# A change to a kernel

A Trainium2 kernel in Tile for eight cores. Each change is traced through the code before it is run; then its result is given, and at the end why.

## The inputs

From the reference program:

~~~python
kernel_name = 'mk_adj_seq_d1_adj_r2_a7f8b7'
~~~

The reference program's inputs, by name, type and shape, before any split over the cores:

~~~text
x: bfloat16 [8, 1024, 256]
adj: bfloat16 [8, 1024, 1024]
L0_gnn_Wq: bfloat16 [256, 256]
L0_gnn_bq: bfloat16 [256]
L0_gnn_Wk: bfloat16 [256, 256]
L0_gnn_bk: bfloat16 [256]
L0_gnn_Wv: bfloat16 [256, 256]
L0_gnn_bv: bfloat16 [256]
L0_gnn_Wo: bfloat16 [256, 256]
L0_gnn_bo: bfloat16 [256]
L0_gnn_gamma: bfloat16 [256]
L0_gnn_beta: bfloat16 [256]
~~~

## The kernel

This version passes the check below.

~~~python
import math
import concourse.bass as bass
from concourse import mybir
from concourse.libnrt import ArmIdentity, PhysicalAddress, get_dma_mask_from_physical
from concourse.masks import make_identity
BF = mybir.dt.bfloat16
F32 = mybir.dt.float32
AF = mybir.ActivationFunctionType
OP = mybir.AluOpType
N, D, H, DK = 1024, 256, 8, 32
NT = N // 128
CH = [(0, 2), (2, 2), (4, 2), (6, 1), (7, 1)]
SCALE = 1.0 / math.sqrt(DK)
LOGICAL = [ArmIdentity(k, n=128).logical for k in range(128)]
def input_shard_spec():
    b = ("core_a", "core_b", "hbm")
    return {"x": (b, None, None), "adj": (b, None, None)}
def kernel(tc, ins, outs):
    nc = tc.nc
    x, adj, out = ins["x"][:, :, :], ins["adj"][:, :, :], outs[0][:, :, :]
    W = {k: ins["L0_gnn_W" + k][:, :] for k in "qkvo"}
    B = {k: ins["L0_gnn_b" + k][:] for k in "qkvo"}
    with (
        tc.tile_pool(name="const", bufs=1) as cp,
        tc.tile_pool(name="work", bufs=6) as wp,
        tc.tile_pool(name="small", bufs=4) as sp,
        tc.tile_pool(name="ps_s", bufs=3, space=bass.MemoryType.PSUM) as ps_s,
        tc.tile_pool(name="ps_o", bufs=1, space=bass.MemoryType.PSUM) as ps_o,
        tc.tile_pool(name="ps_m", bufs=1, space=bass.MemoryType.PSUM) as ps_m,
    ):
        ident = cp.tile([128, 128], BF, name="ident")
        make_identity(nc, ident[:])
        xr = x[0].rearrange("(p t) d -> p t d", t=NT)
        ar = adj[0].rearrange("(p t) k -> p t k", t=NT)
        xs = [cp.tile([128, 2, D], BF, name=f"xs{i}") for i in range(4)]
        wn = {k: cp.tile([128, 2, D], BF, name=f"wn_{k}") for k in "qkvo"}
        adjn = [cp.tile([128, nt, N], BF, name=f"adjn{c}") for c, (_, nt) in enumerate(CH)]
        bqk = cp.tile([4, 128], BF, name="bqk")
        bv2 = cp.tile([2, 128], BF, name="bv2")
        bo = cp.tile([1, D], BF, name="bo")
        gb = cp.tile([128, 2, D], BF, name="gb")
        def load_x(eng, i):
            eng.dma_start(xs[i][:], xr[:, 2 * i : 2 * i + 2, :])
        def load_w(eng, k):
            eng.dma_start(wn[k][:], W[k].rearrange("(a p) d -> p a d", p=128))
        def load_adj(eng, c):
            t0, nt = CH[c]
            eng.dma_start(adjn[c][:], ar[:, t0 : t0 + nt, :])
        load_x(nc.sync, 0)
        nc.scalar.dma_start(wn["k"][:, 0, :], W["k"][0:128, :])
        nc.sync.dma_start(wn["q"][:, 0, :], W["q"][0:128, :])
        nc.scalar.dma_start(bqk[0:2, :], B["q"].rearrange("(g p) -> g p", p=128))
        nc.scalar.dma_start(bqk[2:4, :], B["k"].rearrange("(g p) -> g p", p=128))
        load_x(nc.sync, 1)
        load_x(nc.sync, 2)
        load_x(nc.sync, 3)
        load_w(nc.sync, "v")
        load_adj(nc.sync, 0)
        nc.sync.dma_start(wn["k"][:, 1, :], W["k"][128:256, :])
        nc.sync.dma_start(wn["q"][:, 1, :], W["q"][128:256, :])
        load_adj(nc.sync, 1)
        load_w(nc.sync, "o")
        nc.sync.dma_start(bv2[:], B["v"].rearrange("(g p) -> g p", p=128))
        nc.sync.dma_start(bo[:], B["o"].unsqueeze(0))
        nc.sync.dma_start(gb[:, 0, :], ins["L0_gnn_gamma"][:].unsqueeze(0).to_broadcast([128, D]))
        nc.sync.dma_start(gb[:, 1, :], ins["L0_gnn_beta"][:].unsqueeze(0).to_broadcast([128, D]))
        for c in range(2, len(CH)):
            load_adj(nc.sync, c)
        one = cp.tile([128, 128], BF, name="one")
        nc.vector.memset(one[:], 1.0)
        mhalf = cp.tile([128, 2], F32, name="mhalf")
        nc.vector.memset(mhalf[:], -0.5)
        warm = sp.tile([128, 1], F32, name="warm")
        nc.scalar.activation(warm[:], mhalf[:, 0:1], AF.Exp)
        wT = {k: cp.tile([128, 2, D], BF, name=f"wT_{k}") for k in "qkvo"}
        xT = cp.tile([128, 2, N], BF, name="xT")
        qT = cp.tile([128, 2, N], BF, name="qT")
        kT = cp.tile([128, 2, N], BF, name="kT")
        v_sb = cp.tile([128, NT, H, DK + 1], BF, name="v_sb")
        nc.vector.memset(v_sb[:, :, :, DK : DK + 1], 1.0)
        adjT = [cp.tile([128, NT, nt, 128], BF, name=f"adjT{c}") for c, (_, nt) in enumerate(CH)]
        bT = cp.tile([128, 4], F32, name="bT")
        bvT = cp.tile([128, 2], BF, name="bvT")
        brow = cp.tile([1, D], BF, name="brow")
        onat = [cp.tile([128, nt, 2, 128], BF, name=f"onat{c}") for c, (_, nt) in enumerate(CH)]
        oT = [cp.tile([128, 2, nt * 128], BF, name=f"oT{c}") for c, (_, nt) in enumerate(CH)]
        ysb = [cp.tile([128, nt, D], BF, name=f"ysb{c}") for c, (_, nt) in enumerate(CH)]
        recv = [cp.tile([128, 8, nt * D], BF, name=f"recv{c}") for c, (_, nt) in enumerate(CH)]
        outv = out.rearrange("r (p t) d -> p r t d", t=NT)
        S_, V_ = nc.scalar, nc.vector
        LAST = len(CH) - 1
        fins = {}
        def ps(pool, shape, dt):
            if pool == "s":
                return ps_s.tile(shape, dt, name="s_ps", tag="s")
            if pool == "o":
                return ps_o.tile(shape, dt, name="o_ps", tag="o")
            return ps_m.tile(shape, dt, name="m_ps", tag="m")
        def evict(eng, dst, src, bias=None):
            if eng is nc.scalar:
                if bias is None:
                    nc.scalar.copy(dst, src)
                else:
                    nc.scalar.activation(dst, src, AF.Identity, bias=bias)
            elif bias is None:
                nc.vector.tensor_copy(dst, src)
            else:
                nc.vector.tensor_scalar(dst, src, bias, None, op0=OP.add)
        def w_mm(pt, k, gs):
            for a in range(2):
                for n, g in enumerate(gs):
                    nc.tensor.transpose(
                        pt[:, a, n * 128 : (n + 1) * 128], wn[k][:, g, a * 128 : (a + 1) * 128], ident[:]
                    )
        def x_mm(pt, i):
            for a in range(2):
                for j in range(2):
                    nc.tensor.transpose(
                        pt[:, a, j * 128 : (j + 1) * 128], xs[i][:, j, a * 128 : (a + 1) * 128], ident[:]
                    )
        def proj_mm(pp, k, g, i):
            for a in range(2):
                nc.tensor.matmul(
                    pp, wT[k][:, a, g * 128 : (g + 1) * 128], xT[:, a, i * 256 : (i + 1) * 256], start=(a == 0), stop=(a == 1)
                )
        def w_step(k, pool="m"):
            pt = ps(pool, [128, 2, 256], BF)
            w_mm(pt, k, [0, 1])
            return lambda: evict(V_, wT[k][:], pt[:])
        def wkq1_step():
            pt = ps("m", [128, 2, 2, 128], BF)
            w_mm(pt[:, 0], "k", [1])
            w_mm(pt[:, 1], "q", [1])
            def ev():
                evict(V_, wT["k"][:, :, 128:256], pt[:, 0])
                evict(V_, wT["q"][:, :, 128:256], pt[:, 1])
            return ev
        def p_step(k, g, pairs, pool="m"):
            pp = ps(pool, [128, len(pairs) * 256], F32)
            for n, i in enumerate(pairs):
                proj_mm(pp[:, n * 256 : (n + 1) * 256], k, g, i)
            dst = (kT if k == "k" else qT)[:, g, pairs[0] * 256 : (pairs[-1] + 1) * 256]
            col = (2 if k == "k" else 0) + g
            return lambda: evict(V_, dst, pp[:], bias=bT[:, col : col + 1])
        def v_step(i, pool="m"):
            pp = ps(pool, [128, 2, D], F32)
            for j in range(2):
                for a in range(2):
                    nc.tensor.matmul(
                        pp[:, j, :], xT[:, a, (2 * i + j) * 128 : (2 * i + j + 1) * 128], wT["v"][:, a, :],
                        start=(a == 0), stop=(a == 1),
                    )
            return lambda: evict(
                V_, v_sb[:, 2 * i : 2 * i + 2, :, 0:DK], pp[:].rearrange("p t (h d) -> p t h d", h=H)
            )
        def brow_step():
            pt = ps("m", [128, 2], BF)
            nc.tensor.transpose(pt[:], bv2[:], ident[0:2, 0:2])
            nc.vector.tensor_copy(bvT[:], pt[:])
            pb = ps("m", [1, D], F32)
            for a in range(2):
                nc.tensor.matmul(pb[:], bvT[:, a : a + 1], wT["o"][:, a, :], start=(a == 0), stop=False)
            nc.tensor.matmul(pb[:], one[0:1, 0:1], bo[:], start=False, stop=True)
            return lambda: evict(V_, brow[:], pb[:])
        def adj_step(c, hf, pool="m"):
            nt = CH[c][1]
            nj = 8 // nt
            pt = ps(pool, [128, nj, nt, 128], BF)
            src = adjn[c][:].rearrange("p t (k j) -> p t j k", j=NT)
            for j in range(nj):
                for t in range(nt):
                    nc.tensor.transpose(pt[:, j, t, :], src[:, t, hf * nj + j, :], ident[:])
            return lambda: nc.vector.tensor_scalar(
                adjT[c][:, hf * nj : hf * nj + nj, :, :], pt[:], 1e-8, None, op0=OP.max
            )
        def o_step(c, gs, pool="m"):
            nt = CH[c][1]
            pt = ps(pool, [128, len(gs), nt, 128], BF)
            for n, g in enumerate(gs):
                for t in range(nt):
                    nc.tensor.transpose(pt[:, n, t, :], onat[c][:, t, g, :], ident[:])
            return lambda: evict(
                V_, oT[c][:, gs[0] : gs[-1] + 1, :], pt[:].rearrange("p g t q -> p g (t q)")
            )
        pys = {}
        def y_res(c, pool="m"):
            t0, nt = CH[c]
            py = pys[c] = ps(pool, [128, nt, D], F32)
            for t in range(nt):
                tt = t0 + t
                nc.tensor.matmul(py[:, t, :], ident[:], xs[tt // 2][:, tt % 2, :], start=(t == 0), stop=False,
                                 skip_group_check=True)
                nc.tensor.matmul(py[:, t, :], one[0:1, 0:128], brow[:], start=False, stop=False, skip_group_check=True)
        def y_proj(c, gs):
            nt = CH[c][1]
            for t in range(nt):
                for g in gs:
                    nc.tensor.matmul(
                        pys[c][:, t, :], oT[c][:, g, t * 128 : (t + 1) * 128], wT["o"][:, g, :],
                        start=False, stop=(g == 1), skip_group_check=True,
                    )
        def y_ln(c):
            nt = CH[c][1]
            py = pys[c]
            st = sp.tile([128, nt, 6], F32, name="st")
            mv = sp.tile([128, nt, 2], F32, name="mv")
            rs = sp.tile([128, nt], F32, name="rs")
            z = sp.tile([128, nt, D], F32, name="z")
            for t in range(nt):
                nc.vector.bn_stats(st[:, t, :], py[:, t, :])
            for t in range(nt):
                nc.vector.bn_aggr(mv[:, t, :], st[:, t, :])
            nc.vector.tensor_scalar(rs[:], mv[:, :, 1], 1e-5, None, op0=OP.add)
            nc.gpsimd.tensor_tensor(rs[:], rs[:], mhalf[:, 0:nt], op=OP.pow)
            for t in range(nt):
                nc.vector.scalar_tensor_tensor(
                    z[:, t, :], py[:, t, :], mv[:, t, 0:1], gb[:, 0, :], op0=OP.subtract, op1=OP.mult
                )
            def fin():
                for t in range(nt):
                    nc.vector.scalar_tensor_tensor(
                        ysb[c][:, t, :], z[:, t, :], rs[:, t : t + 1], gb[:, 1, :], op0=OP.mult, op1=OP.add
                    )
            fins[c] = fin
        with tc.collective(
            replica_groups=[list(range(8))], shared_outs=[r[:] for r in recv], sems=len(CH)
        ) as cc:
            def exchange(c):
                t0, nt = CH[c]
                for arm in tc.SwitchCoreId([mybir.EngineType.Pool, mybir.EngineType.SP], n=128):
                    me = arm.logical % 8
                    base = int(arm) // 8 * 8
                    zero = next(PhysicalAddress.from_phys(k) for k in range(base, base + 8) if LOGICAL[k] % 8 == 0)
                    if me:
                        cc.remote_dma(
                            recv[c][:, me, :],
                            ysb[c][:].rearrange("p t d -> p (t d)"),
                            remote_sem=cc.sems[c],
                            pid=zero.pnc,
                            routing_id=zero.rid,
                            dma_engine_mask=get_dma_mask_from_physical(arm.pa.phys, zero.phys),
                        )
                    else:
                        total = sum(
                            bin(get_dma_mask_from_physical(k, zero.phys)).count("1")
                            for k in range(base, base + 8)
                            if k != zero.phys
                        )
                        if c == 0:
                            cc.wait_entry_barrier(synchronizes=[recv[0][:]])
                        cc.wait_inc(cc.sems[c], total, acquire=[recv[c][:]])
                        nc.sync.dma_start(outv[:, 0, t0 : t0 + nt, :], ysb[c][:])
                        nc.sync.dma_start(
                            outv[:, 1:8, t0 : t0 + nt, :],
                            recv[c][:, 1:8, :].rearrange("p r (t d) -> p r t d", t=nt),
                        )
            bats = []
            for c, (t0, nt) in enumerate(CH):
                for g in range(2):
                    nb = 2 * nt
                    bats += [(c, g, i, nb) for i in range(nb)]
            n = len(bats)
            sps, pes, pms, ops = {}, {}, {}, {}
            fill = [None]
            def score(b):
                c, g, i, nb = bats[b]
                t0, nt = CH[c]
                nk = NT // nb
                s = [ps("s", [128, 2, nk, nt * 128], F32) for _ in range(2)]
                for k2 in range(nk):
                    kt = i * nk + k2
                    for h in range(4):
                        r = h * DK
                        nc.tensor.matmul(
                            s[h // 2][:, h % 2, k2, :],
                            kT[r : r + DK, g, kt * 128 : (kt + 1) * 128],
                            qT[r : r + DK, g, t0 * 128 : (t0 + nt) * 128],
                            start=True,
                            stop=True,
                        )
                sps[b] = s
            def soft(b):
                pes[b] = wp.tile([128, 4, 512], BF, name="pe")
                s = sps.pop(b)
                for pr in range(2):
                    nc.scalar.activation(
                        pes[b][:, 2 * pr : 2 * pr + 2, :],
                        s[pr][:].rearrange("p h k q -> p h (k q)"),
                        AF.Exp,
                        scale=SCALE,
                    )
            def mask(b, eng, lo, hi):
                c, g, i, nb = bats[b]
                nt = CH[c][1]
                nk = NT // nb
                if b not in pms:
                    pms[b] = wp.tile([128, 4, nk, nt * 128], BF, name="pm")
                eng.tensor_tensor(
                    pms[b][:, lo:hi].rearrange("p h k q -> p h (k q)"),
                    pes[b][:, lo:hi, :],
                    adjT[c][:, i * nk : (i + 1) * nk, :, :]
                    .rearrange("p k t q -> p (k t q)")
                    .unsqueeze(1)
                    .to_broadcast([128, hi - lo, 512]),
                    op=OP.mult,
                )
            def pv(b):
                c, g, i, nb = bats[b]
                nt = CH[c][1]
                nk = NT // nb
                if i == 0:
                    full = ps("o", [128, 512], F32)
                    ops[c, g] = full[:, 0 : nt * 4 * (DK + 1)].rearrange("p (t h d) -> p t h d", t=nt, h=4)
                    fill[0] = full
                o, pm = ops[c, g], pms[b]
                for h in range(4):
                    for k2 in range(nk):
                        kt = i * nk + k2
                        for t in range(nt):
                            nc.tensor.matmul(
                                o[:, t, h, :],
                                pm[:, h, k2, t * 128 : (t + 1) * 128],
                                v_sb[:, kt, g * 4 + h, :],
                                start=(i == 0 and k2 == 0 and h == 0 and t == 0),
                                stop=(i == nb - 1 and k2 == nk - 1 and h == 3 and t == nt - 1),
                                skip_group_check=True,
                            )
                if b > 3:
                    for _ in range(5):
                        nc.tensor.matmul(
                            fill[0][:, 384:512], ident[:], ident[:], start=False, stop=False, skip_group_check=True
                        )
            def norm(b):
                c, g, i, nb = bats[b]
                nt = CH[c][1]
                if i == nb - 1:
                    o = ops[c, g]
                    rc = sp.tile([128, nt, 4, 1], F32, name="rc")
                    nc.vector.reciprocal(rc[:], o[:, :, :, DK : DK + 1])
                    nc.vector.tensor_tensor(
                        onat[c][:, :, g, :].rearrange("p t (h d) -> p t h d", h=4),
                        o[:, :, :, 0:DK],
                        rc[:].to_broadcast([128, nt, 4, DK]),
                        op=OP.mult,
                    )
            ET = mybir.EngineType
            with tc.manual_schedule(engines={ET.PE, ET.DVE, ET.Activation, ET.Pool}):
                wu = ps("m", [128, 512], F32)
                for _ in range(16):
                    nc.tensor.matmul(wu[:, 0:128], one[:], one[:], start=True, stop=True)
                wk0 = ps("s", [128, 2, 128], BF)
                w_mm(wk0, "k", [0])
                evict(V_, wT["k"][:, :, 0:128], wk0[:])
                x0 = ps("s", [128, 2, 256], BF)
                x_mm(x0, 0)
                evict(S_, xT[:, :, 0:256], x0[:])
                wq0 = ps("s", [128, 2, 128], BF)
                w_mm(wq0, "q", [0])
                evict(V_, wT["q"][:, :, 0:128], wq0[:])
                x1 = ps("o", [128, 2, 256], BF)
                x_mm(x1, 1)
                bp = ps("m", [128, 4], BF)
                nc.tensor.transpose(bp[:], bqk[:], ident[0:4, 0:4])
                nc.vector.tensor_copy(bT[:], bp[:])
                kp = ps("s", [128, 256], F32)
                proj_mm(kp[:], "k", 0, 0)
                qp = ps("s", [128, 256], F32)
                proj_mm(qp[:], "q", 0, 0)
                evict(V_, kT[:, 0, 0:256], kp[:], bias=bT[:, 2:3])
                evict(S_, qT[:, 0, 0:256], qp[:], bias=bT[:, 0:1])
                evict(V_, xT[:, :, 256:512], x1[:])
                x2 = ps("s", [128, 2, 2, 512], BF)
                x_mm(x2[:, 0, :, 0:256], 2)
                x_mm(x2[:, 0, :, 256:512], 3)
                evict(V_, xT[:, :, 512:1024], x2[:, 0, :, 0:512])
                score(0)
                p_step("k", 0, [1])()
                w_mm(x2[:, 1, :, 0:256], "v", [0, 1])
                evict(V_, wT["v"][:], x2[:, 1, :, 0:256])
                A, C = {}, {}
                A[0] = [lambda: p_step("k", 0, [2, 3], "o")]
                C[0] = [lambda: adj_step(0, 0)]
                A[1] = [lambda: v_step(0, "o"), wkq1_step]
                C[1] = [lambda: adj_step(0, 1, "o")]
                A[2] = [lambda: p_step("k", 1, [0, 1]), lambda: p_step("q", 1, [0, 1], "o")]
                C[2] = [lambda: v_step(1)]
                A[3] = [lambda: v_step(2, "o"), lambda: p_step("k", 1, [2, 3])]
                C[3] = [lambda: v_step(3, "o")]
                A[4] = [lambda: p_step("q", 0, [1])]
                A[5] = [lambda: adj_step(1, 0)]
                A[6] = [lambda: adj_step(1, 1)]
                A[7] = [lambda: w_step("o")]
                C[7] = [brow_step]
                A[8] = [lambda: p_step("q", 0, [2, 3])]
                C[8] = [lambda: p_step("q", 1, [2, 3])]
                PV = {4: [0, 1], 5: [2, 3], 6: [4]}
                nxt = 5
                for w in range(7, n + 2):
                    PV[w] = []
                    while nxt <= w - 2 and nxt < n and len(PV[w]) < 2:
                        PV[w].append(nxt)
                        nxt += 1
                def put(d, w, f):
                    d.setdefault(w, []).append(f)
                D1, D2 = {}, {}
                f = 0
                for c, (t0, nt) in enumerate(CH):
                    nb = 2 * nt
                    if c > 1:
                        put(A, f - (3 if c == LAST else 2), lambda c=c: adj_step(c, 0))
                        if nt == 2:
                            put(A, f - 1, lambda c=c: adj_step(c, 1))
                    e = f + 2 * nb + 1
                    if c < LAST - 1:
                        put(C, e + 1, lambda c=c: put(D1, e_of[c] + 2, o_step(c, [0, 1])))
                        put(C, e + 2, lambda c=c: y_res(c))
                        put(C, e + 3, lambda c=c: y_proj(c, [0, 1]))
                        put(D2, e + 4, lambda c=c: y_ln(c))
                        put(D2, e + 5, lambda c=c: (fins[c](), exchange(c)))
                    f += 2 * nb
                e_of = {}
                f = 0
                for c, (t0, nt) in enumerate(CH):
                    e_of[c] = f + 4 * nt + 1
                    f += 4 * nt
                def dmask(b):
                    if b < n - 1:
                        mask(b, nc.vector, 2 if pool2(b) else 1, 4)
                    else:
                        mask(b, nc.vector, 2, 4)
                def pool2(b):
                    return b % 2 == 1 and 4 < b < n - 3
                for w in range(n):
                    soft(w)
                    evs = [fn() for fn in A.get(w, [])]
                    for fn in D1.get(w, []):
                        fn()
                    if evs:
                        evs.pop(0)()
                    if w:
                        dmask(w - 1)
                    for e in evs:
                        e()
                    for fn in D2.get(w, []):
                        fn()
                    pvs = PV.get(w, [])
                    for b in pvs[:1]:
                        pv(b)
                        norm(b)
                    if w + 1 < n:
                        score(w + 1)
                    for fn in C.get(w, []):
                        e = fn()
                        if e:
                            e()
                    for b in pvs[1:]:
                        pv(b)
                        norm(b)
                    if w < n - 1:
                        mask(w, nc.gpsimd, 0, 2 if pool2(w) else 1)
                p, l = LAST - 1, LAST
                o_step(p, [0, 1], "s")()
                y_res(p, "s")
                y_res(l)
                y_proj(p, [0, 1])
                mask(n - 1, nc.vector, 0, 2)
                dmask(n - 2)
                pv(n - 2)
                mask(n - 1, nc.vector, 2, 4)
                o_step(l, [0], "s")()
                pv(n - 1)
                y_proj(l, [0])
                norm(n - 1)
                y_ln(p)
                o_step(l, [1], "s")()
                y_proj(l, [1])
                fins[p]()
                exchange(p)
                y_ln(l)
                fins[l]()
                exchange(l)
~~~

## The check

Each version is built for the chip and then run in the instruction-level simulator with its race detector on. The run must end, and the outputs must be finite and agree with the reference within bounds. A version can fail by a data race, a semaphore race, a deadlock, NaN or inf, wrong values, a read of memory that it has not written, or a refusal by the build. The simulator fills memory that was never written with NaN and refuses most reads of bytes that still belong to an earlier tile. Tile gives a tile its slot at its first write; tiles of one tag take their slots in the order in which the code first writes them, while other ready work may be reordered; a deadlock over slots is found when the kernel is built.

## Change 1, to the kernel above

~~~diff
--- before.py
+++ after.py
@@ -199,29 +199,20 @@
                         pys[c][:, t, :], oT[c][:, g, t * 128 : (t + 1) * 128], wT["o"][:, g, :],
                         start=False, stop=(g == 1), skip_group_check=True,
                     )
-        def y_ln(c):
-            nt = CH[c][1]
+        def y_ln(c, t):
             py = pys[c]
-            st = sp.tile([128, nt, 6], F32, name="st")
-            mv = sp.tile([128, nt, 2], F32, name="mv")
-            rs = sp.tile([128, nt], F32, name="rs")
-            z = sp.tile([128, nt, D], F32, name="z")
-            for t in range(nt):
-                nc.vector.bn_stats(st[:, t, :], py[:, t, :])
-            for t in range(nt):
-                nc.vector.bn_aggr(mv[:, t, :], st[:, t, :])
-            nc.vector.tensor_scalar(rs[:], mv[:, :, 1], 1e-5, None, op0=OP.add)
-            nc.gpsimd.tensor_tensor(rs[:], rs[:], mhalf[:, 0:nt], op=OP.pow)
-            for t in range(nt):
-                nc.vector.scalar_tensor_tensor(
-                    z[:, t, :], py[:, t, :], mv[:, t, 0:1], gb[:, 0, :], op0=OP.subtract, op1=OP.mult
-                )
-            def fin():
-                for t in range(nt):
-                    nc.vector.scalar_tensor_tensor(
-                        ysb[c][:, t, :], z[:, t, :], rs[:, t : t + 1], gb[:, 1, :], op0=OP.mult, op1=OP.add
-                    )
-            fins[c] = fin
+            st = sp.tile([128, 6], F32, name="st")
+            mv = sp.tile([128, 2], F32, name="mv")
+            rs = sp.tile([128, 1], F32, name="rs")
+            z = sp.tile([128, D], F32, name="z")
+            nc.vector.bn_stats(st[:], py[:, t, :])
+            nc.vector.bn_aggr(mv[:], st[:])
+            nc.vector.tensor_scalar(rs[:], mv[:, 1:2], 1e-5, None, op0=OP.add)
+            nc.gpsimd.tensor_tensor(rs[:], rs[:], mhalf[:, 0:1], op=OP.pow)
+            nc.vector.scalar_tensor_tensor(z[:], py[:, t, :], mv[:, 0:1], gb[:, 0, :], op0=OP.subtract, op1=OP.mult)
+            fins[c, t] = lambda: nc.vector.scalar_tensor_tensor(
+                ysb[c][:, t, :], z[:], rs[:], gb[:, 1, :], op0=OP.mult, op1=OP.add
+            )
         with tc.collective(
             replica_groups=[list(range(8))], shared_outs=[r[:] for r in recv], sems=len(CH)
         ) as cc:
@@ -325,8 +316,8 @@
                                 stop=(i == nb - 1 and k2 == nk - 1 and h == 3 and t == nt - 1),
                                 skip_group_check=True,
                             )
-                if b > 3:
-                    for _ in range(5):
+                if 3 < b < n - 2:
+                    for _ in range(4):
                         nc.tensor.matmul(
                             fill[0][:, 384:512], ident[:], ident[:], start=False, stop=False, skip_group_check=True
                         )
@@ -402,31 +393,31 @@
                         nxt += 1
                 def put(d, w, f):
                     d.setdefault(w, []).append(f)
-                D1, D2 = {}, {}
+                D1, D2, X = {}, {}, {}
                 f = 0
                 for c, (t0, nt) in enumerate(CH):
                     nb = 2 * nt
                     if c > 1:
-                        put(A, f - (3 if c == LAST else 2), lambda c=c: adj_step(c, 0))
+                        put(A, f - (3 if c == LAST else 1), lambda c=c: adj_step(c, 0))
                         if nt == 2:
-                            put(A, f - 1, lambda c=c: adj_step(c, 1))
+                            put(A, f + 1, lambda c=c: adj_step(c, 1))
                     e = f + 2 * nb + 1
                     if c < LAST - 1:
-                        put(C, e + 1, lambda c=c: put(D1, e_of[c] + 2, o_step(c, [0, 1])))
+                        put(C, e + 1, lambda c=c, e=e: put(D1, e + 2, o_step(c, [0, 1])))
                         put(C, e + 2, lambda c=c: y_res(c))
                         put(C, e + 3, lambda c=c: y_proj(c, [0, 1]))
-                        put(D2, e + 4, lambda c=c: y_ln(c))
-                        put(D2, e + 5, lambda c=c: (fins[c](), exchange(c)))
+                        put(D2, e + 4, lambda c=c: y_ln(c, 0))
+                        put(D2, e + 5, lambda c=c: fins[c, 0]())
+                        put(D2, e + 5, lambda c=c: y_ln(c, 1))
+                        put(D2, e + 6, lambda c=c: fins[c, 1]())
+                        put(X, e + 6, lambda c=c: exchange(c))
                     f += 2 * nb
-                e_of = {}
-                f = 0
-                for c, (t0, nt) in enumerate(CH):
-                    e_of[c] = f + 4 * nt + 1
-                    f += 4 * nt
+                p, l = LAST - 1, LAST
                 def dmask(b):
                     if b < n - 1:
                         mask(b, nc.vector, 2 if pool2(b) else 1, 4)
                     else:
+                        mask(b, nc.vector, 1, 2)
                         mask(b, nc.vector, 2, 4)
                 def pool2(b):
                     return b % 2 == 1 and 4 < b < n - 3
@@ -456,26 +447,26 @@
                     for b in pvs[1:]:
                         pv(b)
                         norm(b)
-                    if w < n - 1:
-                        mask(w, nc.gpsimd, 0, 2 if pool2(w) else 1)
-                p, l = LAST - 1, LAST
-                o_step(p, [0, 1], "s")()
+                    mask(w, nc.gpsimd, 0, 2 if pool2(w) else 1)
+                    for fn in X.get(w, []):
+                        fn()
+                    if w == n - 2:
+                        ev_o = o_step(p, [0, 1], "s")
+                ev_o()
                 y_res(p, "s")
                 y_res(l)
                 y_proj(p, [0, 1])
-                mask(n - 1, nc.vector, 0, 2)
-                dmask(n - 2)
                 pv(n - 2)
-                mask(n - 1, nc.vector, 2, 4)
+                dmask(n - 1)
                 o_step(l, [0], "s")()
                 pv(n - 1)
                 y_proj(l, [0])
+                y_ln(p, 0)
                 norm(n - 1)
-                y_ln(p)
                 o_step(l, [1], "s")()
                 y_proj(l, [1])
-                fins[p]()
+                y_ln(l, 0)
+                fins[p, 0]()
                 exchange(p)
-                y_ln(l)
-                fins[l]()
+                fins[l, 0]()
                 exchange(l)
~~~

### Trace

1. Hunks in order.
 - `y_ln(c, t)`: tiles `st [128,6]`, `mv [128,2]`, `rs [128,1]`, `z [128,256]` per row tile; `fins` keyed `(c, t)`.
 - `pv`: filler matmuls on `fill[0][:, 384:512]` go from 5 to 4 and stop for `b >= n - 2`.
 - Schedule: adj steps for c>1 move to `f - 1` and `f + 1` (tag "m"); `y_ln` is split over D2 slots e+4 and e+5, fins over e+5 and e+6; `exchange` goes into new dict `X` at e+6; `e_of` is removed.
 - `dmask(n-1)` gains head 1..2; Pool now masks batch n-1 too.
 - Tail: `o_step(p, [0, 1], "s")` is issued at w == n-2 and evicted after the loop; `dmask(n - 2)` and `mask(n - 1, vector, 0, 2)` are removed; order of `y_ln`/`fins` changes.

2. Numbers. nt = 2,2,2,1,1, so `2*nb` = 8,8,8,4,4; f = 0,8,16,24,28; n = 32; LAST = 4, p = 3, l = 4. For c = 0,1,2, e = f+9 = 9, 17, 25. PV gives w=4: 0,1; w=5: 2,3; w=6: 4; then pv(b) at w = b+2, up to pv(29) at w=31.

3. `y_ln`: is each operand legal and written? `bn_stats(st[:], py[:, t, :])` has 256 fp32 from one PSUM tensor; `bn_aggr` gives `mv`; `mv[:, 1:2]` is [128,1], matching `rs[:]`. Pool's pow reads `rs` and `mhalf[:, 0:1]`, both SBUF, so the Trainium skill's rule that GpSimd cannot touch PSUM holds. The z operation has one PSUM tensor input (`py`) and `gb` in SBUF, within the skill's limit of one PSUM tensor input for VectorE. The lambda closes over this call's own `z`, `rs`, `c`, `t`, so there is no late binding. Each tag has 4 slots and at most two generations wait for a fin. Footprint shrinks.

4. Are both halves of `ysb` written before exchange? For c=0: `y_ln(0,0)` at D2 13; at 14 `fins[0,0]` then `y_ln(0,1)`; at 15 `fins[0,1]`, then X 15 runs `exchange(0)`. c=1: 21, 22, 23, X 23. c=2: 29, 30, 31, X 31, and 31 is the last trip of `range(n)`, so nothing is dropped. For p and l, nt = 1, so `fins[p, 0]` and `fins[l, 0]` cover the whole tile. The names exist before use. Closed.

5. Tag "m" has one slot; does a new tile come up before the old one's last reader has been issued?
 - `o_step` at C e+1 = 10, 18, 26, evicted by D1 at 11, 19, 27; `y_res` at C 11, 19, 27; last reader of `py` is `y_ln(c,1)` at 14, 22, 30.
 - A entries from w=9: adj(2,0) at 15, adj(2,1) at 17, adj(3,0) at 23, adj(4,0) at 25.
 - Against c=0: 15 comes after 14. 17 is evicted before the o_step of 18. Against c=1: 23 comes after 22. 25 is evicted before 26. `y_res(l)` comes after 30.
 A functions run before D2 in a trip, so a collision at e+5 would have blocked; none lies there. The fins read `z`, `rs`, `gb`, not `py`. No slot cycle.

6. Is adjT ready at its readers? adj(2,0) covers k tiles 0..3, batches i=0,1 (16, 17), first read by Pool's `mask(16)` at w=16; written at w=15. adj(2,1) covers i=2,3, first read by batch 18 at w=18; its eviction is first in DVE's w=17 work after the PE transposes. c=2's g=1 batches 20..23 come later. adj(3,0) has nj = 8, whole, written at 23, read at 24. adj(4,0) at 25 against batch 28. All writers precede their readers in code, so the tracked dependency is the right one.

7. The loop variable `e` is rebound by `for e in evs` and `e = fn()`. The C lambda that needs it is `lambda c=c, e=e:`, bound at definition. It adds D1 at e+2 while trip e+1 runs, so the entry is read. `p, l` is now defined before the loop.

8. Masks of batch 31. `mask(w, nc.gpsimd, 0, 2 if pool2(w) else 1)` at w=31: 31 < 29 is false, so Pool writes head 0. `dmask(31)` writes 1..2 and 2..4. Heads 0,1,2,3 are covered before `pv(31)`. The removed `dmask(n - 2)`: does batch 30 lose heads? Loop trip w=31 calls `dmask(w - 1)` = `dmask(30)`, heads 1..4, and Pool wrote head 0 at w=30. The removed call only repeated them.

9. Early `o_step(3)` at w=30. Needs `onat[3]` for both g: batches 24..27; `pv(27)` and its norm are at w=29. Written. Slot: tag "s" has 3 slots of 4 KiB (2 banks). score(31), earlier in trip 30, takes two; the third held a score(30) tile read by `soft(30)` at the head of trip 30. In trip 31 nothing asks for "s", since `if w + 1 < n` is false. After the loop `ev_o()` reads, then `y_res(3,"s")` takes a score(31) slot freed by `soft(31)`, `o_step(4,[0])` the other, and `o_step(4,[1])` the slot `ev_o` freed. Three slots suffice with `pys[3]` still live.

10. Tail on PE: y_res(3), y_res(4), y_proj(3), pv(30), o_step(4,[0]), pv(31), y_proj(4,[0]), o_step(4,[1]), y_proj(4,[1]). `pv(30)` takes the single "o" slot after `norm(29)` at w=31. `o_step(4,[0])` reads g=0 of onat[4], from norm(29). DVE: ev_o, dmask(31), eviction, y_ln(3,0), norm(31), eviction, y_ln(4,0), fins. `y_ln(3,0)` waits on y_proj(3) only; norm(31) waits on pv(31); the second eviction waits on transposes behind norm(31). Each wait points backwards.

11. Filler: columns 384..511 lie outside `o` (264 or 132 columns) and are never read; with `start=False` they clear no bits. Fewer of them changes no value; pv(31) has its own `start` at pv(30).

12. Pool: could exchange block it in a cycle? In trip 31 Pool runs mask(31), then exchange(2), whose source comes from DVE's fins[2,1], needing the pow of w=30, earlier on Pool. Pow(3) and pow(4) come after, then exchange(3), exchange(4). If core 0's Pool holds in `wait_inc`, peers still send, since the printed nonzero arm waits on no later message of core 0. Semaphore totals and order 0..4 are unchanged; each c has its own `cc.sems[c]`. The internals of `cc` are not printed.

13. Weighing. No place yields a fault. The riskiest accesses are the "m" slot against the later `y_ln(c,1)`, closed by `put(A, f - (3 if c == LAST else 1), ...)` landing at 15 and 23, one trip after the readers at 14 and 22, and the "s" slot held over trip 31, closed by `if w + 1 < n`. The forecast is a pass.

Verdict before the run: it passes the check (chance of passing: 90 in 100).

### Result

The version passed the check.

## Why change 1 passed

A near version failed with a data race:

~~~text
concourse.bass_interp.WorkerRaceCondition: Worker process crashed during simulation: 1 (exit code 1)
Worker 1 raised bass_rust.RaceCondition: Multi-core race on recv2_195: prior op issued by core 3, current op issued by core 3 (detected on core 0)
WRITE(recv2_195) without proper synchronization with prior op WRITE(recv2_195) that updates collective_2_88 to 16, but this WRITE only waited on collective_2_88 >= 0.
[cut]
~~~

From that version to this one:

~~~diff
--- before.py
+++ after.py
@@ -457,6 +457,4 @@
                 y_res(l)
                 y_proj(p, [0, 1])
-                fins[p - 1, 1]()
-                exchange(p - 1)
                 pv(n - 2)
                 dmask(n - 1)
~~~

The easiest place to break is the number of sends per chunk. In `exchange(c)` each nonzero core pushes into `recv[c][:, me, :]` on core 0, and nothing printed makes a second push from the same core wait until the first has landed on core 0. One call per chunk is therefore what keeps it right. This rule comes from the code and the message.

For c = 2, f = 16 and e = 25, so `put(X, e + 6, lambda c=c: exchange(c))` falls at w = 31, the last trip of `range(n)`, later in the same trip than `fins[2, 1]`, which D2 runs at 31. The tail calls only `exchange(p)` and `exchange(l)`, that is 3 and 4. Chunks 0 and 1 go out at 15 and 23, so five chunks make five calls.

The near version kept the X entry and also ran `fins[p - 1, 1]()` and `exchange(p - 1)` in the tail, with p - 1 = 2. Chunk 2 was sent twice. The message fits: both WRITEs to `recv2_195` were issued by core 3 and detected on core 0; the prior one updates `collective_2_88` to 16, and the later one waited only on >= 0. The prior op is likely the trip-31 send and the later one the tail send; the message does not name the instructions.

On a chip. No chip run of this version is shown, and a pass in the simulator leaves that open.

The trace in hindsight. The forecast was right. Step 4 decided it: it places `exchange(2)` at X 31, the last trip, and gives the tail only p and l, which is one send per chunk. It checks for a dropped send rather than a doubled one, but the same enumeration excludes both. After recounting, one clause is false, without effect on the verdict: step 1 says the adj steps for c > 1 move to `f - 1` and `f + 1`, but chunk 4's step stays at `f - 3`. Step 5 uses the right trip for it, 25. The other steps hold. Step 12 left open whether core 0's Pool "holds in `wait_inc`"; by default it executes nothing and holds no engine, so that doubt closes without the argument about peers. The same step notes that the internals of `cc` are not printed; the verdict did not rest on them. The pass settles that the slot orders of steps 5 and 9 do not deadlock, since a deadlock over slots is found when the kernel is built.

To carry over. When a change moves a remote send from a tail into a scheduled table, count the calls per chunk over both places, including the last loop trip. A second push into the same receive slice needs its own ordering after the first.
